# A change to a kernel

A Trainium2 kernel in raw Bass. Each change is traced through the code before it is run; then its result is given, and at the end why.

## The inputs

From the reference program:

~~~python
kernel_name = 'mk_recurrent_d1_jaxref_r4_06ed44'
~~~

The reference program's inputs, by name, type and shape:

~~~text
L0_attn_x: float32 [2, 4096, 256]
L0_attn_wq: float32 [256, 256]
L0_attn_bq: float32 [256]
L0_attn_wk: float32 [256, 256]
L0_attn_bk: float32 [256]
L0_attn_wv: float32 [256, 256]
L0_attn_bv: float32 [256]
L0_attn_wo: float32 [256, 256]
L0_attn_bo: float32 [256]
L0_attn_dw_w: float32 [256, 1, 3]
L0_attn_dw_b: float32 [256]
L0_attn_pw_w: float32 [192, 256]
L0_attn_pw_b: float32 [192]
L0_attn_rel_scale: float32 []
L0_ffn_Wr: float32 [8, 256]
L0_ffn_br: float32 [8]
L0_ffn_Wl1: float32 [8, 256, 1024]
L0_ffn_bl1: float32 [8, 1024]
L0_ffn_Wl2: float32 [8, 512, 256]
L0_ffn_bl2: float32 [8, 256]
L0_ffn_biases_N: float32 [8]
~~~

## The kernel

This version passes the check below. Parts that the changes do not touch are left out, as marked.

~~~python
from contextlib import ExitStack
import concourse.bass as bass
import numpy as np
from concourse import mybir
P = 128
F32 = mybir.dt.float32
BF16 = mybir.dt.bfloat16
I32 = mybir.dt.int32
U32 = mybir.dt.uint32
ACT = mybir.ActivationFunctionType
ALU = mybir.AluOpType
AX = mybir.AxisListType
ds = bass.ds
BATCH, SEQ, D = 2, 4096, 256
TOKENS = BATCH * SEQ
TILES = TOKENS // P
# ... lines 17 to 23 left out
EXPERTS, HID, TOPK = 8, 512, 2
NB = 3
HC = HID // P
GROUP = 4
GTOK = GROUP * P
GROUPS_PER_SEQ = SEQ // GTOK
SLOT_PAIRS = TOKENS * TOPK // (2 * P) + EXPERTS
PAIR = 2 * P
SLOTS = SLOT_PAIRS * PAIR
KSLOTS = 4
XSLOTS = 4
FSLOTS = 8
STEPS = TILES // GROUP
TH = GROUP * HEADS
PAIRS = TH * SAMPLES
NJ = 2 * REACH + 1
KNOTS = 2 * REACH
SCALE = float(DH) ** -0.5
BATCHED = 4
HSLOTS = 4
LAG = 2
BLOCKS = 4
RB = SAMPLES // BLOCKS
BQ = BLOCKS * TH
BLOCK_KNOTS = KNOTS - BLOCKS
PARTS = BLOCK_KNOTS + 2
SUB = 32
SUBS = P // SUB
KEYS = 64
BAND = HEADS * KEYS
BAND_RUN = (HEADS - 1) * KEYS + NJ
BSLOTS = 2 * GROUP
HPAIRS = HEADS // 2
RG = P // (2 * DH)
SLOPES = P + 2 * REACH - 1
SKEYS = SUB + 2 * REACH - 1
# ... lines 60 to 66 stand in the diff
    a[-1] = RHO
    return [float(v) for v in a]
class Chain:
    def __init__(self, eng, sem, base=0):
        self.eng, self.sem, self.base, self.n = eng, sem, base, 0
    def count(self, ins):
        self.n += 1
        ins.then_inc(self.sem, 1)
    def wait(self):
        self.eng.wait_ge(self.sem, self.base + self.n)
    def __call__(self, ins):
        self.count(ins)
        self.wait()
def project_block(nc, io, dram, keep):
    with ExitStack() as ctx:
        def sb(name, shape, dt=F32):
            return ctx.enter_context(nc.sbuf_tensor(name, shape, dt))
        def ps(name, shape, dt=F32):
            return ctx.enter_context(nc.psum_tensor(name, shape, dt))
        def sem(name):
            return ctx.enter_context(nc.semaphore(name))
        x_in = sb("x_in", [P, 2, GROUP, D])
        xn = sb("xn", [P, 2, GROUP, D])
        xnT = sb("xnT", [P, 2, KC, GTOK])
        wqkv = sb("wqkv", [P, KC, 3 * D])
        wr = sb("wr", [P, KC, EXPERTS])
        bv_bc = sb("bv_bc", [P, D])
        br_bc = sb("br_bc", [P, EXPERTS])
        bqk_col = sb("bqk_col", [P, 2 * KC])
        v = sb("v", [P, 2, GROUP, 2, D])
        zeros = sb("zeros", [P, 4 * D])
# ... lines 98 to 132 left out
        go = sem("go1")
# ... lines 134 to 141 left out
        def _(sp):
# ... lines 143 to 161 left out
            with sp.Fori(0, GROUPS_PER_SEQ - 2) as t:
# ... lines 163 to 186 left out
        def _(pool):
# ... lines 188 to 201 left out
            def slopes_of_k(t, u):
                n = BATCH * t + u
                pool.wait_ge(k_sloped, n + 1)
                pool.sem_inc(go, 1)
# ... lines 206 to 211 left out
            with pool.Fori(0, GROUPS_PER_SEQ) as t:
                for u in range(BATCH):
                    n = BATCH * t + u
                    pool.wait_ge(xn_ready, n + 1)
                    pool.sem_inc(go, 1)
# ... lines 217 to 224 left out
        def _(act):
# ... lines 226 to 256 left out
            with act.Fori(0, GROUPS_PER_SEQ - 1) as t:
# ... lines 258 to 263 left out
        def _(pe):
# ... lines 265 to 301 left out
            with pe.Fori(0, GROUPS_PER_SEQ - 1) as t:
# ... lines 303 to 308 left out
        def _(dve):
            V = nc.vector
            for u in range(2):
                dve.sem_inc(xn_stored[u], 16)
                dve.sem_inc(v_stored[u], 16 * 2)
            dve.sem_inc(xnT_ready, 1)
            dve.sem_inc(r_free, 1)
            dve.sem_inc(qk_free, 2)
            dve.sem_inc(k_sloped, 1)
            dve.sem_inc(v_free, 2)
# ... lines 319 to 331 left out
            def layernorm(t, u):
# ... lines 333 to 338 left out
                dve.sem_inc(go, 1)
# ... lines 340 to 375 left out
            with dve.Fori(0, GROUPS_PER_SEQ - 1) as t:
# ... lines 377 to 384 left out
def route_block(nc, io, dram, keep):
    with ExitStack() as ctx:
# ... lines 387 to 392 left out
        TE = [P, TILES, EXPERTS]
# ... lines 394 to 396 left out
        top = sb("top", [P, TILES])
# ... lines 398 to 401 left out
        picked = sb("picked", [P, TOPK, TILES])
        count = expw
        zero_te = sb("zero_te", [P, TILES])
# ... lines 405 to 413 left out
        slot = sb("slot", [P, TOPK, TILES])
        tile_row = sb("tile_row", [1, SLOT_PAIRS])
        tile_exp = sb("tile_exp", [1, SLOT_PAIRS])
# ... lines 417 to 455 left out
        go = sem("go")
# ... lines 457 to 472 left out
        def _(pool):
# ... lines 474 to 479 left out
            nc.gpsimd.iota(keep["tile_exp"][:], pattern=[[PAIR, SLOT_PAIRS]], base=0, channel_multiplier=0).then_inc(consts, 1)
# ... lines 481 to 483 left out
            def scatter(t, u):
# ... lines 485 to 488 left out
                pool.sem_inc(go, 1)
                pool.wait_ge(xrow_loaded[u], 16 * t + 16)
                pool.sem_inc(go, 1)
# ... lines 492 to 500 left out
            with pool.Fori(1, TILES // XSLOTS) as t:
# ... lines 502 to 506 left out
            for u in range(XSLOTS):
                pool.wait_ge(scattered[u], 16 * TOPK * (TILES // XSLOTS))
        @block.sync
        def _(sp):
# ... lines 511 to 527 left out
            def store_s(t, u, after=None, pos_of=None):
                for a in range(GROUP):
# ... lines 530 to 534 left out
                    elif after:
                        load_keys(*after, a + KSLOTS - GROUP)
# ... lines 537 to 550 left out
            with sp.Fori(2, GROUPS_PER_SEQ - 1) as t:
# ... lines 552 to 559 left out
            for u in range(2):
                sp.wait_ge(pos_stored[u], 16 * (GROUPS_PER_SEQ + 1))
                sp.wait_ge(sx_stored[u], 16 * 2 * 2 * (TILES // 2 + 1))
        @block.scalar
        def _(act):
# ... lines 565 to 569 left out
            def copy_s(t, u, a, after=None, first=False):
                n = (2 * t + u) * GROUP + a
                pair = (2 * t + u) * (GROUP // 2) + a // 2
                if not first:
                    act.wait_ge(s_done, n * RG)
                for g in range(RG - 1):
                    if after and g < 2:
                        mask_q(*after, g)
                    if g == 0:
                        act.wait_ge(sx_stored[a % 2], 16 * 2 * 2 * (pair + 1))
# ... lines 580 to 587 left out
            def first_half(t, first=False):
                for a in range(GROUP):
                    copy_s(t, 0, a, (t, 0, a + 1) if a + 1 < GROUP else (t, 1, 0), first=first and a == 0)
                    if first and a == 1:
                        gelu(t, 0)
            def second_half(t, first=False, last=False):
                copy_s(t, 1, 0, (t, 1, 1))
                if not first:
# ... lines 596 to 599 left out
                copy_s(t, 1, 3, None if last else (t + 1, 0, 0))
# ... lines 601 to 603 left out
            first_half(0, first=True)
            act.wait_ge(exp_in, 1)
            nc.scalar.activation(expw[:], prod[:], ACT.Exp).then_inc(exp_out, 1)
            second_half(0, first=True)
            with act.Fori(1, GROUPS_PER_SEQ - 1) as t:
# ... lines 609 to 614 left out
            second_half(end, last=True)
            tanh(end, 1)
        @block.tensor
        def _(pe):
# ... lines 619 to 660 left out
            with pe.Fori(1, GROUPS_PER_SEQ) as t:
# ... lines 662 to 665 left out
        def _(dve):
# ... lines 667 to 671 left out
            def copy_last(t, u, a):
                n = (2 * t + u) * GROUP + a
                pair = (2 * t + u) * (GROUP // 2) + a // 2
                dve.wait_ge(sx_stored[a % 2], 16 * 2 * 2 * (pair + 1))
# ... lines 676 to 712 left out
            for u in range(2):
                dve.sem_inc(pos_stored[u], 16)
                dve.sem_inc(sx_stored[u], 16 * 2 * 2)
            dve.sem_inc(s_free, RG - 1)
            dve.sem_inc(s_free_last, 1)
            dve.sem_inc(off_ready, 1)
# ... lines 719 to 757 left out
            for k in range(TOPK):
                V.tensor_tensor(keep["gate"][:, k], picked[:, k], top[:], ALU.mult)
# ... lines 760 to 766 left out
            V.tensor_copy(total[:], upto[:, TILES - 1, :]).then_inc(totals_ready, 1)
# ... lines 768 to 787 left out
            with dve.Fori(1, GROUPS_PER_SEQ) as t:
# ... lines 789 to 812 left out
def mix_block(nc, io, dram, keep):
    with ExitStack() as ctx:
# ... lines 815 to 830 left out
        hid = sb("hid", [P, HSLOTS, HC, PAIR])
# ... lines 832 to 859 left out
        pA = ps("pA", [P, HC, PAIR])
        pB = ps("pB", [P, HC, PAIR])
# ... lines 862 to 864 left out
        w1_loaded = [sem(f"w1_loaded{u}") for u in range(2)]
# ... lines 866 to 870 left out
        go = sem("go3")
# ... lines 872 to 875 left out
        xsT_ready = sem("xsT_ready")
        a_done = sem("a_done")
        b_done = sem("b_done")
        a_ready = sem("a_ready")
        b_ready = sem("b_ready")
        hid_ready = sem("hid_ready")
        y_done = sem("y_done")
        ys_ready = sem("ys_ready")
        ys_stored = [sem(f"ys_stored{u}") for u in range(2)]
        s_loaded = sem("s_loaded")
        s_used = sem("s_used")
        ends_taken = sem("ends_taken")
        shift_set = sem("shift_set")
        posT_ready = sem("posT_ready")
        posn_loaded = sem("posn_loaded")
        pos_loaded = sem("pos_loaded")
        scored = sem("scored")
        dist_set = sem("dist_set")
        dist_ready = sem("dist_ready")
        shift_ready = sem("shift_ready")
        prob_ready = sem("prob_ready")
        w_ready = sem("w_ready")
        w_stored = sem("w_stored")
        wgt_zeroed = sem("wgt_zeroed")
        band_loaded = [sem(f"band_loaded{f}") for f in range(2)]
        v_loaded = [sem(f"v_loaded{u}") for u in range(2)]
        bt_done = sem("bt_done")
        bt_ready = sem("bt_ready")
        pv_done = sem("pv_done")
        outT_ready = sem("outT_ready")
        pj_done = sem("pj_done")
        pj_ready = sem("pj_ready")
        pj_stored = [sem(f"pj_stored{u}") for u in range(2)]
        chain_sem = sem("attn_chain")
        first_chain = sem("first_chain")
        block = ctx.enter_context(nc.Block())
# ... lines 912 to 918 stand in the diff
                for f in range(2):
                    sp.dma_start(slope[:].rearrange("p (a f) j h -> p f a (j h)", f=2)[:, f],
                                 bass.AP(dram["S"].tensor, (f * TOKENS + it * GTOK) * S_PITCH,
                                         [[S_PITCH, P], [P * S_PITCH, GROUP], [1, KNOTS * HPAIRS]])).then_inc(s_loaded, 16)
                sp.dma_start(posn[:].rearrange("p (a c) -> p a c", a=GROUP),
                             dram["pos"][ds(it * GTOK, GTOK), :].rearrange("(a p) c -> p a c", p=P)).then_inc(posn_loaded, 16)
            def reload_slope(it):
                sp.wait_ge(s_used, it)
                sp.wait_ge(ends_taken, it)
                sp.wait_ge(dist_set, it)
                load_slope(it)
            def load_pos(it):
                sp.dma_start(pos[:].rearrange("p (a c) -> p a c", a=GROUP),
                             dram["pos"][ds(it * GTOK, GTOK), :].rearrange("(a p) c -> p a c", p=P)).then_inc(pos_loaded, 16)
            def store_weights(group, u):
                sp.wait_ge(w_ready, group + 1)
                for s in range(SUBS):
                    sp.dma_start(bass.AP(dram["band"].tensor, (u * GROUP * P + s * SUB) * BAND,
                                         [[BAND + 1, SUB], [P * BAND, GROUP], [1, BAND_RUN]]),
                                 wgt[s * SUB:(s + 1) * SUB].rearrange("p (a h) k -> p a (h k)", a=GROUP)[:, :, 0:BAND_RUN]
                                 ).then_inc(w_stored, 16)
            def tile_in(group, u, a, first=False):
                n, f = group * GROUP + a, a % 2
                if not (first and a < 2):
                    sp.wait_ge(pv_done, KC * n)
                for e in range(2):
                    sp.dma_start(v[e * KEYS:(e + 1) * KEYS, f],
                                 bass.AP(dram["v"].tensor, (e * VROWS + n * P) * D,
                                         [[D, KEYS], [SUB * D, SUBS], [1, D]])).then_inc(v_loaded[f], 16)
                if a == 0:
                    sp.wait_ge(w_stored, 16 * SUBS * (group + 1))
                sp.dma_start(band[:, f], bass.AP(dram["band"].tensor, (u * GROUP + a) * P * BAND,
                                                 [[BAND, P], [1, BAND]])).then_inc(band_loaded[f], 16)
                if not (first and a < 3):
# ... lines 953 to 956 left out
            def next_group(group, u, first=False, more=True, last=False):
                store_weights(group, u)
                for a in range(GROUP):
                    if a == 2 and more:
                        reload_slope(group + 3)
                    tile_in(group, u, a, first=first)
                    if a == 0 and not last:
# ... lines 964 to 966 left out
            sp.dma_start(wo[:], io["w_oT"].rearrange("(k p) n -> p k n", p=P)).then_inc(wo_loaded, 16)
            sp.dma_start(bo[:], dram["bias"][:, 0, D:]).then_inc(wo_loaded, 16)
            load_pos(0)
            for it in range(1, 3):
                reload_slope(it)
            next_group(0, 0, first=True)
            with sp.Fori(0, (STEPS - 4) // 2) as i:
                next_group(2 * i + 1, 1)
                next_group(2 * i + 2, 0)
            for group in range(STEPS - 3, STEPS):
                next_group(group, group % 2, more=False, last=group == LAST)
            for n in range(TILES - 3, TILES):
                store_proj(n, n % 2)
            for f in range(2):
                sp.wait_ge(pj_stored[f], 16 * (TILES // 2 + 1))
        @block.gpsimd
        def _(pool):
            def load_xs(n, u):
                pool.dma_start(xs[:, u], dram["xs"][ds(n * PAIR, PAIR), :].rearrange("(a p) c -> p a c", p=P)).then_inc(
                    xs_loaded[u], 16)
            def expert(n):
                return pool.value_load(keep["tile_exp"][0:1, ds(n, 1)], min_val=0, max_val=EXPERTS - 1)
            def load_w1(n, u):
                pool.dma_start(w1[:, u], io["w_l1"][ds(expert(n), 1), :, :].rearrange("o (k p) n -> p (o k) n", p=P)).then_inc(
                    w1_loaded[u], 16)
            def load_b1(n, u):
                pool.dma_start(b1[:, u], io["b_l1T"][ds(expert(n), 1), :, :].rearrange("o p c -> p (o c)")).then_inc(
                    b1_loaded[u], 16)
            def load_b2(n, u):
                pool.dma_start(b2[:, u], dram["bias"][:, ds(expert(n), 1), 0:D].rearrange("k o n -> k (o n)")).then_inc(
                    b2_loaded[u], 16)
# ... lines 998 to 1039 stand in the diff
        def _(act):
            def evacuate_x(n):
                act.wait_ge(xsT_done, n + 1)
                nc.scalar.activation(xsT[:], pX[:], ACT.Identity).then_inc(xsT_ready, 1)
            def silu(n, u, pair):
                act.wait_ge(b1_loaded[u], 16 * pair + 16)
                act.wait_ge(a_done, n + 1)
                if not (isinstance(n, int) and n < 2):
                    act.wait_ge(hid_ready, n - 1)
                for c in range(HC):
                    ins = nc.scalar.activation(act_a[:, u, c], pA[:, c], ACT.Silu, bias=b1[:, u, c:c + 1])
                ins.then_inc(a_ready, 1)
            def evacuate_b(n, h, u):
                act.wait_ge(b_done, n + 1)
                if not (isinstance(n, int) and n < HSLOTS):
                    act.wait_ge(y_done, n - HSLOTS + 1)
                for c in range(HC):
                    ins = nc.scalar.activation(hid[:, h, c], pB[:, c], ACT.Identity, bias=b1[:, u, HC + c:HC + c + 1])
                ins.then_inc(b_ready, 1)
            def evacuate_y(n, u, pair):
                act.wait_ge(y_done, n + 1)
                if not (isinstance(n, int) and n < 2):
                    act.wait_ge(ys_stored[u], 16 * pair)
                nc.scalar.activation(ys[:, u], pY[:], ACT.Identity).then_inc(ys_ready, 1)
            def evacuate_band(t, c):
                act.wait_ge(bt_done, t * KC + c + 1)
                act.wait_ge(pv_done, t * KC + c + 1)
                nc.scalar.activation(bandT[:, c * SUBS:(c + 1) * SUBS], pBT[:], ACT.Identity).then_inc(bt_ready, 1)
            def evacuate_out(t):
                act.wait_ge(pv_done, KC * t + 2 * KC)
                nc.scalar.activation(outT[:].rearrange("p c q -> p (c q)"), pO[:, 0], ACT.Identity).then_inc(outT_ready, 1)
            def evacuate_proj(t, u, half_t):
                act.wait_ge(pj_done, t + 1)
                act.wait_ge(pj_stored[u], 16 * half_t + 16)
                nc.scalar.activation(pj[:, u], pO[:, 1], ACT.Identity).then_inc(pj_ready, 1)
            def by_block(ap):
                return ap.rearrange("p (b t r) -> p t b r", b=BLOCKS, r=RB)
            def by_token(ap):
                return ap.rearrange("p (t b r) -> p t b r", b=BLOCKS, r=RB)
            def prepare(it):
                act.wait_ge(posn_loaded, 16 * it + 16)
                if not (isinstance(it, int) and it == 0):
                    act.wait_ge(scored, it)
                for b in range(BLOCKS):
                    ins = nc.scalar.activation(posT[:, b].rearrange("p (t r) -> p t r", r=RB), by_token(posn[:])[:, :, b],
                                               ACT.Identity, bias=shift[:, b:b + 1])
                ins.then_inc(posT_ready, 1)
                act.wait_ge(s_loaded, 16 * 2 * it + 16 * 2)
                for dst, first in ((base, 0), (last4, KNOTS - BLOCKS)):
                    nc.scalar.activation(dst[:].rearrange("p b (g h) -> p g b h", h=HPAIRS), slope[:, :, first:first + BLOCKS],
                                         ACT.Identity)
                nc.scalar.activation(tail4[:, BLOCKS - 1].rearrange("p (g h) -> p g h", h=HPAIRS), slope[:, :, KNOTS - 1],
                                     ACT.Identity).then_inc(ends_taken, 1)
                dist = parts[:, PARTS - 1]
                nc.scalar.activation(by_block(dist), by_token(posn[:]), ACT.Abs).then_inc(dist_set, 1)
                act.wait_ge(dist_set, it + 1)
                nc.scalar.activation(dist, dist, ACT.Identity, scale=rel_neg[:, 0:1]).then_inc(dist_ready, 1)
            def exponent(it):
                act.wait_ge(shift_ready, it + 1)
                if not (isinstance(it, int) and it == 0):
                    act.wait_ge(w_ready, it)
                nc.scalar.activation(by_token(prob[:]), by_block(score[:]), ACT.Exp, scale=SCALE).then_inc(prob_ready, 1)
            def period(n, h, pair, t=None, before=None):
                u = h % 2
                if t is not None:
                    evacuate_band(t, 0)
# ... lines 1106 to 1118 stand in the diff
            prepare(0)
            for k in range(HC):
                act.dma_start(w2[:, k].rearrange("p (e n) -> p e n", e=EXPERTS),
                              io["w_l2"].rearrange("e (k p) n -> k p e n", p=P)[k]).then_inc(w2_loaded, 16)
# ... lines 1123 to 1139 stand in the diff
            pv_group(0, first=True)
            with act.Fori(1, STEPS - 3) as g:
                pv_group(g)
# ... lines 1143 to 1152 stand in the diff
            def expert(n):
                return pe.value_load(keep["tile_exp"][0:1, ds(n, 1)], min_val=0, max_val=EXPERTS - 1)
            def transpose_x(n, u, pair):
                pe.wait_ge(xs_loaded[u], 16 * pair + 16)
                if not (isinstance(n, int) and n == 0):
                    pe.wait_ge(xsT_ready, n)
                for s in range(2):
                    for k in range(KC):
                        tr = nc.tensor.transpose(pX[:, k, s * P:(s + 1) * P], xs[:, u, s, k * P:(k + 1) * P], eye[:])
                tr.then_inc(xsT_done, 1)
            def times_w1(dst, u, o, some):
                for c in some:
                    for k in range(KC):
                        mm = nc.tensor.matmul(dst[:, c], w1[:, u, k, o * HID + c * P:o * HID + (c + 1) * P], xsT[:, k],
                                              start=(k == 0), stop=(k == KC - 1))
                return mm
            def times_w2(e, h, u, s):
                for c in range(HC):
                    nc.tensor.matmul(pY[:, s], hid[:, h, c, s * P:(s + 1) * P], w2[:, c, ds(e * D, D)],
                                     start=(c == 0), stop=False)
                return nc.tensor.matmul(pY[:, s], ones3[:], b2[:, u], start=False, stop=True)
            def transpose_band(t, u, half_t, c):
                if c == 0:
                    pe.wait_ge(band_loaded[u], 16 * half_t + 16)
                pe.wait_ge(bt_ready, t * KC + c + 1)
                for i in range(SUBS):
                    q = c * SUBS + i
                    tr = nc.tensor.transpose(pBT[:, i], band[:, u, q * 2 * KEYS:(q + 1) * 2 * KEYS], eye[:])
                tr.then_inc(bt_done, 1)
            def times_v(t, u, half_t, c):
                if c == 0:
                    pe.wait_ge(v_loaded[u], 32 * half_t + 32)
                    pe.wait_ge(pj_ready, t + 1)
                pe.wait_ge(bt_ready, t * KC + c + 2)
                for s in range(SUBS):
                    for i in range(SUBS):
                        q = c * SUBS + i
                        col = c * P + s * SUB
                        mm = nc.tensor.matmul(pO[2 * DH * i:2 * DH * (i + 1), 0, col:col + SUB],
                                              v[:, u, s, 2 * DH * q:2 * DH * (q + 1)],
                                              bandT[:, q, s * SUB:(s + 1) * SUB], start=True, stop=True)
                mm.then_inc(pv_done, 1)
            def project(t):
                pe.wait_ge(outT_ready, t + 1)
                for c in range(KC):
# ... lines 1198 to 1234 stand in the diff
                if lagging:
                    times_w2(e, (h - LAG) % HSLOTS, u, 1).then_inc(y_done, 1)
            transpose_x(0, 0, 0)
            pe.wait_ge(ones_set, 1)
            for n in range(LAG):
                period(n, n, n // 2)
            pe.wait_ge(w2_loaded, 16 * HC)
# ... lines 1242 to 1262 stand in the diff
            for f in range(2):
                dve.sem_inc(pj_stored[f], 16)
            dve.sem_inc(pv_done, KC)
            dve.sem_inc(bt_ready, 1)
            dve.sem_inc(pj_ready, 1)
            V.memset(ones3[:], 1.0).then_inc(ones_set, 1)
            for b in range(BLOCKS):
                ins = V.memset(shift[:, b:b + 1], -float(b))
            ins.then_inc(shift_set, 1)
            dve.wait_ge(rel_in, 16)
            V.tensor_scalar(rel_neg[:], rel[:], -1.0 / SCALE, None, ALU.mult).then_inc(rel_set, 1)
            def gate_hidden(n, h):
                dve.wait_ge(a_ready, n + 1)
                dve.wait_ge(b_ready, n + 1)
                V.tensor_tensor(hid[:, h], hid[:, h], act_a[:, h % 2], ALU.mult).then_inc(hid_ready, 1)
            def pairs(ap):
                return ap.rearrange("p (t r) -> p t r", r=SAMPLES)
            def each_sample(ap):
                return ap.unsqueeze(2).broadcast_to([P, TH, SAMPLES])
            def bends(it):
                dve.wait_ge(s_loaded, 16 * 2 * it + 16 * 2)
                bend_v = bend[:].rearrange("p j (g h) -> p g j h", h=HPAIRS)
                V.tensor_tensor(bend_v[:, :, 1:KNOTS], slope[:, :, 1:KNOTS], slope[:, :, 0:KNOTS - 1],
                                ALU.subtract).then_inc(s_used, 1)
            def by_block(ap):
                return ap.rearrange("p (b t r) -> p t b r", b=BLOCKS, r=RB)
            def in_block(ap):
                return ap.rearrange("p (q r) -> p q r", r=RB)
            def each_in_block(ap):
                return ap.unsqueeze(2).broadcast_to([P, BQ, RB])
            def products(it, some):
                if 0 in some:
                    dve.wait_ge(s_used, it + 1)
                    dve.wait_ge(posT_ready, it + 1)
                rows = bend[:].rearrange("p j t -> p (j t)")
                for i in some:
                    ins = V.scalar_tensor_tensor(in_block(parts[:, i]), in_block(posT[:].rearrange("p b q -> p (b q)")),
                                                 float(i + 1 - REACH), each_in_block(rows[:, (i + 1) * TH:(i + 1) * TH + BQ]),
                                                 ALU.max, ALU.mult)
                return ins
            def scores(it, chain):
                dve.wait_ge(ends_taken, it + 1)
                V.tensor_tensor(in_block(parts[:, BLOCK_KNOTS]), in_block(posT[:].rearrange("p b q -> p (b q)")),
                                each_in_block(base[:].rearrange("p b t -> p (b t)")), ALU.mult)
                chain(V.tensor_tensor(tail4[:, 0:3], last4[:, 0:3], last4[:, 1:4], ALU.add))
                dve.wait_ge(dist_ready, it + 1)
                chain.count(V.tensor_tensor(parts[:, 0:7], parts[:, 0:7], parts[:, 7:14], ALU.add))
                chain(V.tensor_tensor(tail4[:, 0:2], tail4[:, 0:2], tail4[:, 2:4], ALU.add))
                chain.count(V.tensor_tensor(parts[:, 0:3], parts[:, 0:3], parts[:, 4:7], ALU.add))
                V.scalar_tensor_tensor(offset[:], last4[:], -float(BLOCKS), tail4[:], ALU.mult, ALU.subtract)
                chain.wait()
                chain(V.tensor_tensor(parts[:, 0:2], parts[:, 0:2], parts[:, 2:4], ALU.add))
                if not (isinstance(it, int) and it == 0):
                    dve.wait_ge(prob_ready, it)
                chain(V.tensor_tensor(score[:], parts[:, 0], parts[:, 1], ALU.add))
                chain.count(V.tensor_tensor(in_block(score[:]), in_block(score[:]),
                                            each_in_block(offset[:].rearrange("p b t -> p (b t)")), ALU.add))
                chain.wait()
                dve.sem_inc(scored, 1)
            def weights(it, batch, chain, first=False):
                if batch == 0:
                    dve.wait_ge(pos_loaded, 16 * it + 16)
                for i in range(BATCHED):
                    j = batch * BATCHED + i
                    ins = V.scalar_tensor_tensor(terms[:, i], pos[:], float(j - REACH), prob[:], ALU.max, ALU.mult)
                chain(ins)
                if batch == 0 and not first:
                    dve.wait_ge(w_ready, it)
                chain(V.tensor_reduce(G[:, :, batch * BATCHED:(batch + 1) * BATCHED].rearrange("p t j -> p j t"),
                                      terms.rearrange("p j (t r) -> p j t r", r=SAMPLES), AX.X, ALU.add))
            def step(it, first=False, last=False):
                chain = Chain(dve, chain_sem, it * CHAIN)
# ... lines 1335 to 1343 stand in the diff
                chain.count(V.tensor_reduce(smax[:], by_block(score[:]), AX.XY, ALU.max))
                if not last:
                    bends(it + 1)
                chain.wait()
                blocks = score[:].rearrange("p (b t r) -> p b t r", b=BLOCKS, r=RB)
# ... lines 1349 to 1367 stand in the diff
                if first:
                    dve.wait_ge(wgt_zeroed, 1)
                else:
# ... lines 1371 to 1377 stand in the diff
            V.memset(gslope[:, :, KNOTS + 1], 1.0)
            bends(0)
            opening = Chain(dve, first_chain)
            opening(products(0, range(BLOCK_KNOTS)))
            gate_hidden(0, 0)
            scores(0, opening)
            gate_hidden(1, 1)
            step(0, first=True)
            with dve.Fori(1, LAST) as it:
                step(it)
            step(LAST, last=True)
            for n in range(FIRST_GATES + GROUP * STEPS, SLOT_PAIRS):
                gate_hidden(n, n % HSLOTS)
def finish_block(nc, io, dram, keep):
    with ExitStack() as ctx:
        def sb(name, shape, dt=F32):
            return ctx.enter_context(nc.sbuf_tensor(name, shape, dt))
        def sem(name):
            return ctx.enter_context(nc.semaphore(name))
        xr = sb("xr", [P, FSLOTS, D])
        proj = sb("proj", [P, FSLOTS, D])
        yk = sb("yk", [P, FSLOTS, TOPK, D])
        idx = sb("idx4", [P, FSLOTS, TOPK], U32)
        moe = sb("moe", [P, 2, D])
        gate = sb("gate4", [P, 2, D])
        x_loaded = [sem(f"x_loaded4{u}") for u in range(FSLOTS)]
        y_loaded = [sem(f"y_loaded4{u}") for u in range(FSLOTS)]
        idx_set = sem("idx_set4")
        go = sem("go4")
        moe_ready = sem("moe_ready")
        gate_ready = sem("gate_ready")
# ... lines 1409 to 1413 left out
        ROUNDS = TILES // FSLOTS
        @block.sync
        def _(sp):
# ... lines 1417 to 1431 left out
            with sp.Fori(1, ROUNDS) as t:
# ... lines 1433 to 1443 left out
        def _(pool):
            def fetch(t, u):
                pool.wait_ge(idx_set, t * FSLOTS + u + 1)
                pool.sem_inc(go, 1)
# ... lines 1448 to 1451 left out
            with pool.Fori(0, ROUNDS) as t:
# ... lines 1453 to 1455 left out
        def _(act):
            with act.Fori(0, ROUNDS) as t:
                for u in range(FSLOTS):
                    act.wait_ge(moe_ready, t * FSLOTS + u + 1)
                    nc.scalar.activation(gate[:, u % 2], moe[:, u % 2], ACT.Silu).then_inc(gate_ready, 1)
        @block.vector
        def _(dve):
            V = nc.vector
            def mix_experts(t, u):
                n = t * FSLOTS + u
                dve.wait_ge(y_loaded[u], 16 * TOPK * (t + 1))
                V.tensor_scalar(moe[:, u % 2], yk[:, u, 0], keep["gate"][:, 0, ds(n, 1)], None, ALU.mult).then_inc(moe_half, 1)
                dve.wait_ge(moe_half, n + 1)
                V.scalar_tensor_tensor(moe[:, u % 2], yk[:, u, 1], keep["gate"][:, 1, ds(n, 1)], moe[:, u % 2],
                                       ALU.mult, ALU.add).then_inc(moe_ready, 1)
            def index(t, u):
                V.tensor_copy(idx[:, u], keep["slot"][:, :, ds(t * FSLOTS + u, 1)].rearrange("p k o -> p (k o)")).then_inc(idx_set, 1)
            def finish(t, u, last):
                n = t * FSLOTS + u
                if not last:
                    index(t + 1, u)
                dve.wait_ge(x_loaded[u], 32 * t + 32)
                dve.wait_ge(gate_ready, n + 1)
                V.tensor_tensor(proj[:, u], proj[:, u], gate[:, u % 2], ALU.mult).then_inc(gated, 1)
                dve.wait_ge(gated, n + 1)
                V.tensor_tensor(proj[:, u], proj[:, u], xr[:, u], ALU.add).then_inc(out_ready, 1)
            def round_of(t, last=False):
                for u in range(FSLOTS):
                    if u < FSLOTS - 1:
                        mix_experts(t, u + 1)
                    elif not last:
                        mix_experts(t + 1, 0)
                    finish(t, u, last)
            for u in range(FSLOTS):
                index(0, u)
            mix_experts(0, 0)
            with dve.Fori(0, ROUNDS - 1) as t:
                round_of(t)
            round_of(ROUNDS - 1, last=True)
def build(nc, io):
# ... lines 1496 to 1506 left out
    with ExitStack() as ctx:
        def sb(name, shape, dt=F32):
            return ctx.enter_context(nc.sbuf_tensor(name, shape, dt))
        keep = {
            "ident": sb("ident", [P, P]),
            "gate": sb("gate", [P, TOPK, TILES]),
            "slot": sb("slot_u", [P, TOPK, TILES], U32),
            "tile_exp": sb("tile_exp_i", [1, SLOT_PAIRS], I32),
        }
        with nc.sbuf_tensor("scores", [P, TILES, EXPERTS], F32) as scores, \
# ... lines 1517 to 1555 left out
~~~

## The check

Each version is built for the chip and then run in the instruction-level simulator with its race detector on. The run must end, and the outputs must be finite and agree with the reference within bounds. A version can fail by a data race, a semaphore race, a deadlock, NaN or inf, wrong values, a read of memory that it has not written, or a refusal by the build. The simulator fills memory that was never written with NaN and refuses most reads of bytes that still belong to an earlier tile.

## Change 1, to the kernel above

~~~diff
--- before.py
+++ after.py
@@ -60,7 +60,7 @@
 S_ROW = SKEYS * HPAIRS
 S_PITCH = S_ROW + HPAIRS
 VROWS = TOKENS + P
-LEAD = SLOT_PAIRS - TILES
+LEAD = SLOT_PAIRS - TILES + GROUP
 def anchors():
     step = np.arange(SAMPLES, dtype=np.float32) * np.float32(1.0 / (SAMPLES - 1))
     a = np.float32(-RHO) * (np.float32(1) - step) + np.float32(RHO) * step
@@ -912,7 +912,9 @@
         LAST = STEPS - 1
         BATCHES = KNOTS // BATCHED
         CHAIN = 5 + 7 + 2 * BATCHES + 2
-        FIRST_GATES = 3
+        FIRST_GATES = 6
+        PREPARE_AFTER = (2, 7)
+        EXPONENT_AFTER = (3, 10)
         @block.sync
         def _(sp):
             def load_slope(it):
@@ -998,42 +1000,40 @@
             def store_y(n, u):
                 pool.dma_start(dram["ys"][ds(n * PAIR, PAIR), :].rearrange("(a p) c -> p a c", p=P), ys[:, u]).then_inc(
                     ys_stored[u], 16)
+            def take_y(n, u):
+                pool.wait_ge(ys_ready, n + 1)
+                pool.sem_inc(go, 1)
+                store_y(n, u)
             def pair_io(n, u, first=False, left=SLOT_PAIRS):
-                lagging = not (isinstance(n, int) and n < LAG)
                 if not first and left > 1:
                     pool.wait_ge(b_done, n)
                     pool.sem_inc(go, 1)
                     load_w1(n + 1, 1 - u)
+                    pool.wait_ge(b_ready, n)
+                    pool.sem_inc(go, 1)
+                    load_b1(n + 1, 1 - u)
                 if left > 2:
                     pool.wait_ge(xsT_done, n + 1)
                     pool.sem_inc(go, 1)
                     load_xs(n + 2, u)
-                if lagging:
-                    pool.wait_ge(ys_ready, n - LAG + 1)
-                    pool.sem_inc(go, 1)
-                    store_y(n - LAG, u)
-                    load_b2(n, u)
-                if left > 2:
-                    pool.wait_ge(b_ready, n + 1)
-                    pool.sem_inc(go, 1)
-                    load_b1(n + 2, u)
+                if not (isinstance(n, int) and n < LAG + 1):
+                    take_y(n - LAG - 1, 1 - u)
+                    load_b2(n - 1, 1 - u)
             nc.gpsimd.memset(wgt[:], 0.0).then_inc(wgt_zeroed, 1)
             for n in range(2):
                 load_xs(n, n)
                 load_w1(n, n)
                 load_b1(n, n)
                 load_b2(n, n)
-            for n in range(LAG):
+            for n in range(4):
                 pair_io(n, n % 2, first=n == 0)
-            with pool.Fori(1, SLOT_PAIRS // 2 - 1) as i:
+            with pool.Fori(2, SLOT_PAIRS // 2 - 1) as i:
                 for u in range(2):
                     pair_io(2 * i + u, u)
-            for n in range(SLOT_PAIRS - 2, SLOT_PAIRS):
+            for n in range(SLOT_PAIRS - 2, SLOT_PAIRS + 1):
                 pair_io(n, n % 2, left=SLOT_PAIRS - n)
             for n in range(SLOT_PAIRS - LAG, SLOT_PAIRS):
-                pool.wait_ge(ys_ready, n + 1)
-                pool.sem_inc(go, 1)
-                store_y(n, n % 2)
+                take_y(n, n % 2)
             for u in range(2):
                 pool.wait_ge(ys_stored[u], 16 * (SLOT_PAIRS // 2))
         @block.scalar
@@ -1106,13 +1106,14 @@
                     if before is not None:
                         evacuate_proj(*before)
                     evacuate_band(t, 1)
-                silu(n, u, pair)
-                evacuate_b(n, h, u)
-                if not (isinstance(n, int) and n == SLOT_PAIRS - 1):
+                if not (isinstance(n, int) and n >= SLOT_PAIRS):
+                    silu(n, u, pair)
+                    evacuate_b(n, h, u)
+                if not (isinstance(n, int) and n >= SLOT_PAIRS - 1):
                     evacuate_x(n + 1)
                 if t is not None:
                     evacuate_out(t)
-                if not (isinstance(n, int) and n < LAG):
+                if not (isinstance(n, int) and (n < LAG or n >= SLOT_PAIRS + LAG)):
                     evacuate_y(n - LAG, u, pair - 1)
             act.wait_ge(rel_set, 1)
             act.wait_ge(shift_set, 1)
@@ -1123,17 +1124,17 @@
             evacuate_x(0)
             for n in range(LEAD):
                 period(n, n % HSLOTS, n // 2)
-                if n % GROUP == 2:
-                    prepare(n // GROUP + 1)
-                if n % GROUP == 3:
-                    exponent(n // GROUP)
+                if n in PREPARE_AFTER:
+                    prepare(PREPARE_AFTER.index(n) + 1)
+                if n in EXPONENT_AFTER:
+                    exponent(EXPONENT_AFTER.index(n))
             def pv_group(g, first=False, more=True, soft=True):
                 for a in range(GROUP):
                     t = g * GROUP + a
                     half_t = g * (GROUP // 2) + a // 2
                     before = None if first and a == 0 else (t - 1, (a + 1) % 2, half_t if a % 2 else half_t - 1)
                     period(t + LEAD, a, half_t + LEAD // 2, t, before)
-                    if a == 2 and more:
+                    if a == 1 and more:
                         prepare(g + 3)
                     if a == 3 and soft:
                         exponent(g + 2)
@@ -1143,10 +1144,7 @@
             pv_group(LAST - 2, more=False)
             pv_group(LAST - 1, more=False, soft=False)
             pv_group(LAST, more=False, soft=False)
-            for n in range(SLOT_PAIRS - LAG, SLOT_PAIRS):
-                evacuate_y(n, n % 2, n // 2)
-                if n == SLOT_PAIRS - LAG:
-                    evacuate_proj(TILES - 1, 1, TILES // 2 - 1)
+            evacuate_proj(TILES - 1, 1, TILES // 2 - 1)
         @block.tensor
         def _(pe):
             eye = keep["ident"]
@@ -1198,37 +1196,42 @@
                     nc.tensor.matmul(pO[:, 1], outT[:, c], wo[:, c], start=(c == 0), stop=False)
                 nc.tensor.matmul(pO[:, 1], ones3[:], bo[:], start=False, stop=True).then_inc(pj_done, 1)
             def open_w2(n, u, pair):
-                e = expert(n)
                 pe.wait_ge(b2_loaded[u], 16 * pair + 16)
                 pe.wait_ge(hid_ready, n + 1)
                 if not (isinstance(n, int) and n == 0):
                     pe.wait_ge(ys_ready, n)
-                return e
-            def period(n, h, pair, t=None, half_t=None, after=False, last=False):
+            def period(n, h, pair, t=None, half_t=None, after=False):
                 u = h % 2
-                lagging = not (isinstance(n, int) and n < LAG)
-                pe.wait_ge(w1_loaded[u], 16 * pair + 16)
-                pe.wait_ge(xsT_ready, n + 1)
-                if not (isinstance(n, int) and n == 0):
-                    pe.wait_ge(a_ready, n)
-                times_w1(pA, u, 0, range(0, 2))
+                lagging = not (isinstance(n, int) and (n < LAG or n >= SLOT_PAIRS + LAG))
+                whole = not (isinstance(n, int) and n >= SLOT_PAIRS)
+                if whole:
+                    pe.wait_ge(w1_loaded[u], 16 * pair + 16)
+                    pe.wait_ge(xsT_ready, n + 1)
+                    if not (isinstance(n, int) and n == 0):
+                        pe.wait_ge(a_ready, n)
+                    times_w1(pA, u, 0, range(0, 2))
                 if t is not None:
                     transpose_band(t, u, half_t, 0)
-                times_w1(pA, u, 0, range(2, 4)).then_inc(a_done, 1)
+                if whole:
+                    times_w1(pA, u, 0, range(2, 4)).then_inc(a_done, 1)
+                if lagging:
+                    e = expert(n - LAG)
                 if after:
                     project(t - 1)
-                if not (isinstance(n, int) and n == 0):
-                    pe.wait_ge(b_ready, n)
-                times_w1(pB, u, 1, range(0, 2))
+                if whole:
+                    if not (isinstance(n, int) and n == 0):
+                        pe.wait_ge(b_ready, n)
+                    times_w1(pB, u, 1, range(0, 2))
                 if t is not None:
                     transpose_band(t, u, half_t, 1)
-                times_w1(pB, u, 1, range(2, 4)).then_inc(b_done, 1)
-                if not last:
+                if whole:
+                    times_w1(pB, u, 1, range(2, 4)).then_inc(b_done, 1)
+                if whole and not (isinstance(n, int) and n == SLOT_PAIRS - 1):
                     transpose_x(n + 1, 1 - u, pair + u)
                 if t is not None:
                     times_v(t, u, half_t, 0)
                 if lagging:
-                    e = open_w2(n - LAG, u, pair - 1)
+                    open_w2(n - LAG, u, pair - 1)
                     times_w2(e, (h - LAG) % HSLOTS, u, 0)
                 if t is not None:
                     times_v(t, u, half_t, 1)
@@ -1242,21 +1245,17 @@
             for n in range(LAG, LEAD):
                 period(n, n % HSLOTS, n // 2)
             pe.wait_ge(wo_loaded, 32)
-            def pv_group(g, first=False, last=False):
+            def pv_group(g, first=False):
                 for a in range(GROUP):
                     t = g * GROUP + a
                     half_t = g * (GROUP // 2) + a // 2
-                    period(t + LEAD, a, half_t + LEAD // 2, t, half_t, after=not (first and a == 0),
-                           last=last and a == GROUP - 1)
+                    period(t + LEAD, a, half_t + LEAD // 2, t, half_t, after=not (first and a == 0))
             pv_group(0, first=True)
-            with pe.Fori(1, STEPS - 1) as g:
+            with pe.Fori(1, LAST - 1) as g:
                 pv_group(g)
-            pv_group(LAST, last=True)
+            pv_group(LAST - 1)
+            pv_group(LAST)
             project(TILES - 1)
-            for n in range(SLOT_PAIRS - LAG, SLOT_PAIRS):
-                e = open_w2(n, n % 2, n // 2)
-                times_w2(e, n % HSLOTS, n % 2, 0)
-                times_w2(e, n % HSLOTS, n % 2, 1).then_inc(y_done, 1)
         @block.vector
         def _(dve):
             V = nc.vector
@@ -1335,9 +1334,9 @@
                 n = it * GROUP + FIRST_GATES
                 def gate(m):
                     if first:
-                        for i in ((2,), (3,), (4, 5), (6,))[m]:
+                        for i in {0: (2,), 1: (3,), 1.5: (4, 5), 2: (6,), 3: (7,), 4: (8, 9)}[m]:
                             gate_hidden(i, i % HSLOTS)
-                    else:
+                    elif m in range(GROUP):
                         gate_hidden(n + m, (FIRST_GATES + m) % HSLOTS)
                 if not first:
                     chain.wait()
@@ -1349,19 +1348,23 @@
                 V.tensor_tensor(blocks, blocks, smax[:, None, :].unsqueeze(3).broadcast_to([P, BLOCKS, TH, RB]),
                                 ALU.subtract).then_inc(shift_ready, 1)
                 if not last:
-                    chain(products(it + 1, range(BLOCK_KNOTS)))
+                    products(it + 1, range(BLOCK_KNOTS // 2))
                 gate(0)
                 if not last:
+                    chain(products(it + 1, range(BLOCK_KNOTS // 2, BLOCK_KNOTS)))
+                gate(1)
+                if not last:
                     scores(it + 1, chain)
-                gate(1)
+                gate(1.5)
                 dve.wait_ge(prob_ready, it + 1)
                 chain(V.tensor_reduce(psum_e[:], pairs(prob[:]), AX.X, ALU.add))
                 chain(V.reciprocal(psum_e[:], psum_e[:]))
                 chain(V.tensor_tensor(pairs(prob[:]), pairs(prob[:]), each_sample(psum_e[:]), ALU.mult))
                 weights(it, 0, chain, first=first)
+                gate(2)
                 weights(it, 1, chain)
-                gate(2)
                 weights(it, 2, chain)
+                gate(3)
                 weights(it, 3, chain)
                 chain(V.tensor_tensor(gslope[:, :, 1:KNOTS], G[:, :, 1:KNOTS], G[:, :, 0:KNOTS - 1], ALU.subtract))
                 chain(V.tensor_scalar(gslope[:, :, KNOTS], gslope[:, :, KNOTS], -1.0, float(REACH), ALU.mult, ALU.add))
@@ -1371,7 +1374,7 @@
                     dve.wait_ge(w_stored, 16 * SUBS * it)
                 V.tensor_tensor(wgt[:, :, 0:NJ], gslope[:, :, 1:KNOTS + 2], gslope[:, :, 0:KNOTS + 1],
                                 ALU.subtract).then_inc(w_ready, 1)
-                gate(3)
+                gate(4)
                 if not last:
                     assert chain.n == CHAIN, chain.n
             V.memset(gslope[:, :, 0], 0.0)
~~~

### Trace

1. The hunks in diff order.
   - LEAD goes from 8 to 12. SLOT_PAIRS = 8192·2/256 + 8 = 72, TILES = 64, STEPS = 16, LAST = 15.
   - FIRST_GATES goes from 3 to 6, and the tuples PREPARE_AFTER and EXPONENT_AFTER are new.
   - Pool: `pair_io` loads b1(n+1) behind `b_ready` n. It stores y(n-3) and loads b2(n-1), both in slot 1-u. The loop bounds move.
   - ACT `period`: silu and evacuate_b are guarded for n ≥ 72, evacuate_x for n ≥ 71 and evacuate_y for n ≥ 74.
   - ACT lead-in and groups: `prepare` and `exponent` move, and the closing y evacuations go.
   - PE: `whole` and `lagging` guards, `expert` read earlier, the closing y loop gone, and groups 14 and 15 in Python.
   - DVE `step`: gates are regrouped, products are split in two, and `gate(4)` closes the step.

2. Index coverage on PE. Periods run over n = 0, 1, then 2..11, then t+12 for t = 0..63, so 12..75. `pe.Fori(1, LAST - 1)` covers g = 1..13, up to n = 67. There n is symbolic, so `whole` and `lagging` are both true, which is right. Groups 14 and 15 (n = 68..75) are Python ints. At n = 71 `transpose_x` is skipped. n = 72 and 73 are lagging with y(70) and y(71), and n = 74 and 75 are neither. So a_done and b_done reach 72, xsT_done 72 and y_done 72. 12 is a multiple of HSLOTS and even, so h = a and pair = half_t + 6 stay right.

3. ACT coverage. silu and evacuate_b run for n ≤ 71, evacuate_x(n+1) for n ≤ 70, and evacuate_y(n-2) for n = 2..73. These match PE. The loop covers g = 1..12 and the rest is Python. `prepare`: 0 at the start, 1 after n=2, 2 after n=7, then g+3 for g = 0..12 gives 3..15. `exponent`: 0 after n=3, 1 after n=10, then g+2 for g = 0..13 gives 2..15. Each index occurs once, in order.

4. Pool coverage. n = 0..3, then `Fori(2, 35)` gives 4..69, then 70, 71 and 72. w1(n+1) and b1(n+1) are loaded for n = 1..70, that is 2..71. xs(n+2) is loaded for n = 0..69, that is 2..71. y(n-3) is stored for n = 3..72, that is 0..69, and the tail takes 70 and 71. b2(n-1) covers 2..71. Each ys slot gets 36 stores, which meets `16 * (SLOT_PAIRS // 2)`.

5. Can the new b1 load overwrite b1 in use? b1(n+1) goes to the slot of n-1. `pool.wait_ge(b_ready, n)` is met after evacuate_b(n-1), which follows silu(n-1) in ACT's FIFO. Closed. For b2, slot 1-u at n held b2(n-3), and `take_y(n - LAG - 1, 1 - u)` waits ys_ready n-2. That follows y_done of y(n-3), incremented by its last matmul. Closed. w1 keeps its wait, b_done n. Each load is issued after its slot's previous load was consumed, so one `*_loaded[u]` never counts two DMAs in flight; the Trainium skill's page on DMA warns of exactly that sharing.

6. Does the later Pool order starve PE? PE period n needs w1(n), xs(n+1) and b2(n-2), all from pair_io(n-1). Its waits are b_done n-1, b_ready n-1, xsT_done n and ys_ready n-3. Those come from PE periods n-2 and n-1 and ACT period n-2. At n = 4, pair_io(3) needs b_done 3, b_ready 3, xsT_done 4 (set in PE period 2) and ys_ready 1. ACT evacuate_y(n-2) needs the store of y(n-4), also in pair_io(n-1). No cycle.

7. Gate counts. After gates 0 and 1, step 0 runs 2, 3, (4,5), 6, 7, (8,9): ten gates = FIRST_GATES + 4. Step it then starts at 4·it+6. `m in range(GROUP)` rejects 1.5 and 4 and admits 0..3. Step 15 runs 66..69, and the tail range(70, 72) runs 70 and 71. Slot (6+m)%4 equals (4it+6+m)%4.

8. Step 0 against ACT, for deadlock.
   - products(1) needs prepare(1), after ACT period 2. That period needs hid_ready 1, from gate 0.
   - Gate 3 needs period 3, whose silu needs hid_ready 2. exponent(0) follows it and releases scores(1) through prob_ready 1.
   - Gates 4 and 5: period 5 needs hid_ready 4, supplied by gate 3. Gates 6 and 7: periods 6 and 7 need hid_ready 5 and 6.
   - prepare(2) waits scored 2, from scores(1), already before gate 4. Its posn load, reload_slope(2), needs s_used 2 and ends_taken 2, which exist.
   - Gates 8 and 9: period 9 needs hid_ready 8, and PE's y(7) the same. Gate 7 gave it.
   - exponent(1) after period 10 needs shift_ready 2 and w_ready 1. Step 1 begins once gate 9 is done, and period 9 is past. Closed.

9. Steady state. Step g ends with w_ready g+1 after gate 4g+9. Band tile 4g is used in period 4g+12. ACT periods to 4g+11 need only hid_ready 4g+10, so w_ready is reachable. Period 4g+12 needs gate 4g+10, which is gate(0) of step g+1; products(g+2) needs prepare(g+2), done after 4g+9. Period 4g+13 needs gate 4g+11, also before scores(g+2). prepare(g+3) then waits scored g+3; scores(g+2) needs prob_ready g+2, from exponent(g+1) after period 4g+11. Met.
   Its posn_loaded comes from reload_slope(g+3), behind tile_in(g,1). That needs pv_done 8g+2, which with the initial 2 means tile 4g-1, in period 4g+11. It also needs s_used g+3 from bends(g+2), early in step g+1. The omitted lines 953 to 956 are not used here. Period 4g+14 needs gate(2) and period 4g+15 needs gate(3) of step g+1, both freed by earlier periods. exponent(g+2) then waits shift_ready g+3 at the head of step g+2, and step g+1 asks nothing past period 4g+13.

10. Tail. PE period 72 needs band tile 60, hence w_ready 16. Step 15 needs exponent(15) after n=67 and gates to 69, all from periods ≤ 69. y(70) then waits for gate 70, which follows step 15 and needs period 70 only. ys_ready 70 is from period 71. The last evacuate_proj(63) follows PE's project(63), fed by outT_ready 64. No cycle.

11. Split products. The first half (i 0..5) carries no increment. Does scores read it unordered? The second half's last instruction is chained and is later on the same in-order VectorE queue, and its wait precedes scores. `if 0 in some` still puts the posT wait before the first half. Its writes to parts[0..5] follow chained reads in scores(it) and, for parts[0..3] from step 1 on, in the previous step's weights. Chain counts: smax 1, products 1, scores 7, softmax 3, weights 8, gslope 2 = 22 = CHAIN (BATCHES = 4). The assert holds.

12. Other reuse. hid slot n%4 is written after y_done n-3, and act_a after hid_ready n-1. pA and pB keep a_ready n and b_ready n before matmul writes, and pY keeps ys_ready n. In pO, times_v still waits pj_ready t+1 after project(t-1), so ACT's read and PE's write of that PSUM are ordered. posT, last4 and the dist part are rewritten only after scored k. `e = expert(n - LAG)` reads at most index 71 and is used within the same period.

13. Weighing. No fault was found. The riskiest new accesses are the b1 and b2 refills in pair_io, closed by `pool.wait_ge(b_ready, n)` and by take_y's `pool.wait_ge(ys_ready, n + 1)`. The riskiest ordering is prepare(g+3) moved before period 4g+14, closed by reload_slope sitting before tile a = 2. What remains is the omitted waits around load_pos and store_proj. The forecast is a pass.

Verdict before the run: it passes the check (chance of passing: 88 in 100).

### Result

The version passed the check.

## Why change 1 passed

A near version deadlocked:

~~~text
DeadlockException: Deadlock detected!
simulate(): machine quiescent with 6 timeline(s) still parked — deadlock:
  The program has branches, so an instruction said to be still to come may never run.
  Core 0: PE is stuck at I-7103 (EventSemaphore, just before kernel.py:1159): xs_loaded0 (Sem180) is 576 and must be >= 592. Everything found on this core that adds to it has run; PL I-4189 (DMACopy, kernel.py:987) is the last in program order.
[cut]
~~~

From that version to this one:

~~~diff
--- before.py
+++ after.py
@@ -1252,6 +1252,7 @@
                     period(t + LEAD, a, half_t + LEAD // 2, t, half_t, after=not (first and a == 0))
             pv_group(0, first=True)
-            with pe.Fori(1, STEPS - 1) as g:
+            with pe.Fori(1, LAST - 1) as g:
                 pv_group(g)
+            pv_group(LAST - 1)
             pv_group(LAST)
             project(TILES - 1)
~~~

The narrow place is the last activation transpose on PE. In `period`, `transpose_x(n + 1, 1 - u, pair + u)` is dropped only when `n` is a Python int: by its own guard at `SLOT_PAIRS - 1`, which is 71, and by `whole` from 72 on. Here a loop variable never satisfies `isinstance(n, int)`. With LEAD = 12, n = 71 is t = 59, in group 14. The passing version ends the loop with `pe.Fori(1, LAST - 1)`, so g = 1..13 and n ≤ 67. It then calls `pv_group(LAST - 1)` in Python, so the guard acts.

The near version used `pe.Fori(1, STEPS - 1)`, g = 1..14. At n = 71 the variable is symbolic, so transpose_x(72, 0, 36) is emitted and waits for `xs_loaded[0]` ≥ 16·36 + 16 = 592. Pool loads xs 0, 2, ..., 70 into slot 0, which is 36 loads or 576. That is the message's pair, and it says every adder it found has run.

The deciding rule comes from the code: each wait target must be reachable by the increments issued, and these guards drop work only for Python ints. The remaining guarded edges also fall in Python-int groups: ACT peels groups 13 to 15, and Pool's `left` is passed explicitly.

On a chip. No chip run of this version is shown, and a pass in the simulator leaves that open.

The trace in hindsight. The forecast was right. Step 2 decided it: groups 14 and 15 are Python ints, so the transpose at n = 71 is skipped.

Step 6, "Those come from PE periods n-2 and n-1 and ACT period n-2": b_done n-1, xsT_done n and y_done n-3 all come from PE period n-2; n-1 supplies none. Step 7, "ten gates = FIRST_GATES + 4": step 0 runs eight, 2..9; ten is the total with gates 0 and 1. Neither slip changes the result.

Step 9, "The omitted lines 953 to 956 are not used here", is too quick: they begin in `tile_in`, whose calls for tiles a = 0 and 1 come before `reload_slope(group + 3)` in the same sync queue. Step 13 rightly leaves the unprinted waits open. The pass settles that in the simulator they neither block nor race.

To carry over. When a lead-in grows and tail work moves into guards of the form `isinstance(n, int)`, find which loop trip holds each guarded edge value, make sure it is unrolled in Python on every engine, and compare the last wait target with the total of the increments.
